# A change to a kernel

A Trainium2 kernel in raw Bass. Each change is traced through the code before it is run; then its result is given, and at the end why.

## The inputs

From the reference program:

~~~python
kernel_name = 'mk_cond_seq_d1_seqx_r2_8b4419'
_drawn_inputs = setup_inputs
def setup_inputs(seed: int=0):
    np.random.seed(seed)
    _w = jnp.asarray
    def _rec_inputs():
        import jax
        import jax.numpy as jnp
        _rk = jax.random.key(seed)
        x = -0.0003929 + 0.9999 * jax.random.normal(jax.random.fold_in(_rk, 1), (4, 1024, 512), jnp.float32)
        _lenS = 1024 - jax.random.randint(jax.random.fold_in(_rk, 7), (4,), 0, max(1, 1024 // 4) + 1, jnp.int32)
        _lenS2 = 1024 - jax.random.randint(jax.random.fold_in(_rk, 8), (4,), 0, max(1, 1024 // 4) + 1, jnp.int32)
        cond_256 = -0.0209273 + 1.04763 * jax.random.normal(jax.random.fold_in(_rk, 11), (4, 128), jnp.float32)
        return (x, cond_256)
    x, cond_256 = _rec_inputs()
    def _L0_cond_setup():
        import jax, jax.numpy as jnp
        import numpy as np
        EPS = 1e-06
        def act_quant(x):
            scale = 127.0 / jnp.clip(jnp.max(jnp.abs(x), axis=-1, keepdims=True), 1e-05, None)
            return jnp.clip(jnp.round(x * scale), -128.0, 127.0) / scale
        def weight_quant(w):
            scale = 1.0 / jnp.clip(jnp.mean(jnp.abs(w)), 1e-05, None)
            return jnp.clip(jnp.round(w * scale), -1.0, 1.0) / scale
        key = jax.random.key(seed)
        k0, k1, k2, k3, k4 = jax.random.split(key, 5)
        B, S, D, FF, C = (4, 2048, 512, 2048, 128)
        return {'x': jax.random.normal(k0, (B, S, D), jnp.float32), 'cond': jax.random.normal(k1, (B, C), jnp.float32), 'norm_w': jax.random.normal(k2, (D, C), jnp.float32) * 0.02, 'up_w': jax.random.normal(k3, (2 * FF, D), jnp.float32) * 0.02, 'down_w': jax.random.normal(k4, (D, FF), jnp.float32) * 0.02}
    _L0_cond_all = _L0_cond_setup()
    _L0_cond_in = {k: v for k, v in _L0_cond_all.items() if k in ('norm_w', 'up_w', 'down_w')}
    del _L0_cond_all
    return {'x': x, 'cond_256': cond_256, 'L0_cond_norm_w': _L0_cond_in['norm_w'], 'L0_cond_up_w': _L0_cond_in['up_w'], 'L0_cond_down_w': _L0_cond_in['down_w']}
def setup_inputs(seed=0):
    import zlib
    import numpy as np
    out = dict(_drawn_inputs(seed))
    spreads = {}
    factors = {}
    for name, (base, spread) in spreads.items():
        noise = np.random.default_rng([zlib.crc32(name.encode()), seed]).standard_normal(out[name].shape)
        drawn = base * np.exp(spread * noise) if base else spread * noise
        out[name] = jnp.asarray(drawn.astype(out[name].dtype))
    for name, factor in factors.items():
        out[name] = (out[name] * factor).astype(out[name].dtype)
    return out
~~~

## The kernel

This version passes the check below.

~~~python
import math
from contextlib import ExitStack
import concourse.bass as bass
from concourse import mybir
P = 128
ALU = mybir.AluOpType
ACT = mybir.ActivationFunctionType
F32 = mybir.dt.float32
I32 = mybir.dt.int32
FP16 = mybir.dt.float16
BF16 = mybir.dt.bfloat16
AX = mybir.AxisListType
RADD = bass.bass_isa.ReduceOp.add
RMAX = bass.bass_isa.ReduceOp.max
ROUND = 1.5 * 2.0 ** 23
EXPONENT = 0x7F800000
RSQRT_SEED = 0x5F3759DF
W_TOP = 2.0 ** 14
X_TOP = 2.0 ** 10
EPS = 1e-6
QMAX = 127.0
CLIP = 1e-5
def bass_cond_norm_geglu_bitlinear(
    nc: bass.Bass,
    x_rows: bass.AP,
    x_cols: bass.AP,
    cond_t: bass.AP,
    norm_t: bass.AP,
    up_t: bass.AP,
    down_t: bass.AP,
    out: bass.AP,
):
    T, D = x_rows.shape
    NB, _, cols = x_cols.shape
    C, B = cond_t.shape
    J = up_t.shape[0]
    KT = D // P
    TB = T // NB
    TT = TB // P
    WJ = 2 * KT * P
    PER_B = NB // B
    DC = WJ // D
    ND = J // DC
    WS = 4
    XS = 3
    assert C == P and TB == 512 and D == 512 and cols == KT * TB and J == 16 and WJ == DC * D
    x_rows = x_rows.rearrange("(b p i) d -> b p (i d)", p=P, i=TT)
    out = out.rearrange("(b p i) d -> b p (i d)", p=P, i=TT)
    ds = bass.ds
    with ExitStack() as ctx:
        def sb(name, shape, dt):
            return ctx.enter_context(nc.sbuf_tensor(name, shape, dt))
        def sem(name):
            return ctx.enter_context(nc.semaphore(name))
        w_hi = sb("w_hi", [P, J * WJ], FP16)
        w_lo = sb("w_lo", [P, J * WJ], FP16)
        w_unscale = sb("w_unscale", [P, J], F32)
        dw = sb("dw", [P, J * D], BF16)
        w_raw = sb("w_raw", [P, WS, WJ], F32)
        xt_raw = sb("xt_raw", [P, KT * TB], F32)
        xr = sb("xr", [P, XS * TT * D], F32)
        xn = sb("xn", [P, 2, TB], F32)
        x_hi = sb("x_hi", [P, 2 * KT * TB], FP16)
        x_lo = sb("x_lo", [P, 2 * KT * TB], FP16)
        g = sb("g", [P, 2, TB], F32)
        h = sb("h", [P, J * TB], F32)
        h_max = sb("h_max", [P, TB], F32)
        scaled = sb("scaled", [P, 2, TB], F32)
        q = sb("q", [P, J * TB], BF16)
        sum_junk = q[:, 0:2 * WJ]
        square_junk = [q[:, 2 * WJ + k * TT * D:2 * WJ + (k + 1) * TT * D] for k in range(2)]
        square_junk.append(w_raw[:, 0, :].bitcast(BF16))
        q_last = w_raw[:].rearrange("p s n -> p (s n)").bitcast(BF16)
        down_sum_raw = xr[:, 2 * TT * D:3 * TT * D].rearrange("p (s n) -> p s n", s=2)
        cond_sb = sb("cond_sb", [P, B], F32)
        norm_sb = scaled[:, 0, :]
        cs_raw = sb("cs_raw", [P, KT * B], F32)
        cs = sb("cs", [P, KT * B], F32)
        cs_unscale = sb("cs_unscale", [P, 1], F32)
        peak = sb("peak", [P, 2], F32)
        peak_all = sb("peak_all", [P, 2], F32)
        p2 = sb("p2", [P, 2], F32)
        cs_scale = sb("cs_scale", [P, 1], F32)
        w_scale = sb("w_scale", [P, 2], F32)
        sumsq = sb("sumsq", [P, TT], F32)
        ms = sb("ms", [P, TT], F32)
        rs = sb("rs", [P, TT], F32)
        rs_t = sb("rs_t", [P, TT], F32)
        row_max = sb("row_max", [P, TT], F32)
        row_rec = sb("row_rec", [P, TT], F32)
        row_scale = sb("row_scale", [P, TT], F32)
        dequant = sb("dequant", [P, TT], F32)
        dequant_last = sb("dequant_last", [P, TT], F32)
        d_sums = sb("d_sums", [P, ND], F32)
        d_sum = sb("d_sum", [P, 1], F32)
        d_total = sb("d_total", [P, 1], F32)
        d_mean = sb("d_mean", [P, 1], F32)
        d_scale = sb("d_scale", [P, 1], F32)
        ident = sb("ident", [P, P], F32)
        ps_u = ctx.enter_context(nc.psum_tensor("ps_u", [P, 4, 512], F32))
        ps_y = ctx.enter_context(nc.psum_tensor("ps_y", [P, 2, 512], F32))
        ps_m = ctx.enter_context(nc.psum_tensor("ps_m", [P, 512], F32))
        ps_s = ctx.enter_context(nc.psum_tensor("ps_s", [P, 512], F32))
        consts_loaded = sem("consts_loaded")
        ident_ready = sem("ident_ready")
        up_loaded = [sem(f"up_loaded{k}") for k in range(WS)]
        down_sum_loaded = [sem("down_sum_loaded0"), sem("down_sum_loaded1")]
        down_loaded = [sem(f"down_loaded{k}") for k in range(WS)]
        xt_loaded = sem("xt_loaded")
        xr_loaded = sem("xr_loaded")
        y_stored = sem("y_stored")
        cs_matmul = sem("cs_matmul")
        cs_step = sem("cs_step")
        cs_peak = sem("cs_peak")
        cs_peak_all = sem("cs_peak_all")
        w_peak = sem("w_peak")
        w_peak_all = sem("w_peak_all")
        w_step = sem("w_step")
        w_scaled = sem("w_scaled")
        w_unscaled = sem("w_unscaled")
        w_hi_ready = sem("w_hi_ready")
        w_ready = sem("w_ready")
        d_summed = sem("d_summed")
        d_sum_ready = sem("d_sum_ready")
        d_total_ready = sem("d_total_ready")
        d_step = sem("d_step")
        d_scale_ready = sem("d_scale_ready")
        d_pass = sem("d_pass")
        dw_ready = sem("dw_ready")
        sumsq_ready = sem("sumsq_ready")
        rs_step = sem("rs_step")
        rs_ready = sem("rs_ready")
        rs_rows = sem("rs_rows")
        xn_ready = sem("xn_ready")
        x_hi_ready = sem("x_hi_ready")
        x_lo_ready = sem("x_lo_ready")
        val_ready = sem("val_ready")
        gate_ready = sem("gate_ready")
        g_ready = sem("g_ready")
        h_abs_ready = sem("h_abs_ready")
        h_ready = sem("h_ready")
        h_max_ready = sem("h_max_ready")
        max_rows = sem("max_rows")
        row_step = sem("row_step")
        scale_ready = sem("scale_ready")
        dequant_ready = sem("dequant_ready")
        scale_rows = sem("scale_rows")
        scaled_ready = sem("scaled_ready")
        q_ready = sem("q_ready")
        round_step = sem("round_step")
        q_act_ready = sem("q_act_ready")
        y_ready = sem("y_ready")
        y_done = sem("y_done")
        CATCH_UP = 4
        SUM_AT = (0, 1, 2, 4, 6, 8, 10, 11)
        def split_at(j):
            return range(j + 2 + (j > CATCH_UP), min(j + 3 + (j >= CATCH_UP), J))
        RS_STEPS = 11
        block = ctx.enter_context(nc.Block())
        @block.sync
        def _(sp):
            def load_up(j, slot):
                sp.dma_start(w_raw[:, slot, :], up_t[j]).then_inc(up_loaded[slot], 16)
            def load_down(chunk, to, loaded):
                sp.dma_start(to, down_t[:, ds(chunk * WJ, WJ)]).then_inc(loaded, 16)
            def load_x(b):
                if not isinstance(b, int) or b >= 1:
                    sp.wait_ge(xn_ready, b * KT)
                sp.dma_start(xt_raw[:], x_cols[b]).then_inc(xt_loaded, 16)
                load_x_rows(b)
            def load_x_rows(b):
                if isinstance(b, int) and b == XS - 1:
                    sp.wait_ge(d_summed, ND)
                if not isinstance(b, int) or b >= XS:
                    sp.wait_ge(y_stored, (b - XS + 1) * TT * 16)
                sp.dma_start(xr[:, ds((b % XS) * (TT * D), TT * D)], x_rows[b]).then_inc(xr_loaded, 16)
            def store_y(b):
                for i in range(TT):
                    sp.wait_ge(y_done, b * TT + i + 1)
                    sp.dma_start(out[b][:, i * D:(i + 1) * D], xr[:, ds((b % XS) * (TT * D) + i * D, D)]).then_inc(y_stored, 16)
            sp.dma_start(cond_sb[:], cond_t).then_inc(consts_loaded, 16)
            sp.dma_start(norm_sb, norm_t).then_inc(consts_loaded, 16)
            load_x_rows(0)
            load_up(0, 0)
            sp.dma_start(xt_raw[:], x_cols[0]).then_inc(xt_loaded, 16)
            for j in range(1, WS):
                load_up(j, j)
            for c in range(2):
                load_down(c, down_sum_raw[:, c, :], down_sum_loaded[c])
            load_x(1)
            with sp.Fori(1, J // WS) as i:
                for k in range(WS):
                    sp.wait_ge(w_ready, WS * i + k - WS + 1)
                    load_up(WS * i + k, k)
                    if k % 2 == 1:
                        c = k // 2
                        sp.wait_ge(d_summed, 2 * i + c - 1)
                        load_down(2 * i + c, down_sum_raw[:, c, :], down_sum_loaded[c])
            load_x(2)
            for c in range(ND):
                if c < WS:
                    sp.wait_ge(w_ready, J - WS + c + 1)
                else:
                    sp.wait_ge(dw_ready, c - WS + 1)
                load_down(c, w_raw[:, c % WS, :], down_loaded[c % WS])
            store_y(0)
            with sp.Fori(XS, NB) as b:
                load_x(b)
                store_y(b - 2)
            store_y(NB - 2)
            store_y(NB - 1)
            sp.wait_ge(y_stored, NB * TT * 16)
        @block.tensor
        def _(pe):
            def up_half(b, j, s, which, as_ready=False):
                bank = ps_u[:, 2 * s + which, :]
                done = (val_ready, gate_ready)[which]
                for kt in range(KT):
                    if as_ready:
                        pe.wait_ge(x_hi_ready, b * KT + kt + 1)
                        pe.wait_ge(x_lo_ready, b * KT + kt + 1)
                    w_at = ds(j * WJ + (which * KT + kt) * P, P)
                    x_at = ds((b % 2) * (KT * TB) + kt * TB, TB)
                    pe.matmul(bank, w_hi[:, w_at], x_hi[:, x_at], start=(kt == 0), stop=False)
                    pe.matmul(bank, w_hi[:, w_at], x_lo[:, x_at], start=False, stop=False)
                    last = pe.matmul(bank, w_lo[:, w_at], x_hi[:, x_at], start=False, stop=(kt == KT - 1))
                last.then_inc(done, 1)
            def gate(b, j, s, first=False, prep=False, as_ready=False):
                n = b * J + j
                if prep:
                    pe.wait_ge(w_ready, j + 1)
                if not first:
                    pe.wait_ge(g_ready, n - 1)
                up_half(b, j, s, 1, as_ready)
            def val(b, j, s, first=False):
                n = b * J + j
                if not first:
                    pe.wait_ge(h_ready, n - 1)
                up_half(b, j, s, 0)
            def turn_max(b):
                pe.wait_ge(h_max_ready, (b + 1) * J)
                if not isinstance(b, int) or b < NB - 1:
                    pe.wait_ge(xn_ready, (b + 2) * KT)
                else:
                    pe.wait_ge(xn_ready, NB * KT)
                for i in range(TT):
                    last = pe.transpose(ps_m[:, i * P:(i + 1) * P], h_max[:, i * P:(i + 1) * P], ident[:])
                last.then_inc(max_rows, 1)
            def spread_scale(b):
                pe.wait_ge(scale_ready, b + 1)
                for i in range(TT):
                    last = pe.transpose(ps_s[:, i * P:(i + 1) * P], row_scale[:, i:i + 1].to_broadcast([P, P]), ident[:])
                last.then_inc(scale_rows, 1)
            def spread_rs(b):
                pe.wait_ge(rs_ready, b + 1)
                if not isinstance(b, int) or b >= 2:
                    pe.wait_ge(scale_ready, b - 1)
                for i in range(TT):
                    last = pe.transpose(ps_m[:, i * P:(i + 1) * P], rs[:, i:i + 1].to_broadcast([P, P]), ident[:])
                last.then_inc(rs_rows, 1)
            def down(b, i, js=range(J)):
                if i >= 2 and js[0] == 0:
                    pe.wait_ge(y_done, b * TT + i - 1)
                for j in js:
                    last = pe.matmul(ps_y[:, i % 2, :], q[:, j * TB + i * P:j * TB + (i + 1) * P],
                                     dw[:, j * D:(j + 1) * D], start=(j == 0), stop=(j == J - 1))
                if js[-1] == J - 1:
                    last.then_inc(y_ready, 1)
            def up_block(b, first=False, last=False):
                gate(b, 0, 0, first, first, as_ready=True)
                if not first:
                    turn_max(b - 1)
                val(b, 0, 0, first)
                if not first:
                    spread_scale(b - 1)
                gate(b, 1, 1, first, first)
                val(b, 1, 1, first)
                with pe.Fori(1, 4) as i:
                    for s in range(2):
                        gate(b, 2 * i + s, s, prep=first)
                        val(b, 2 * i + s, s)
                if not last:
                    spread_rs(b + 1)
                if not first:
                    pe.wait_ge(q_ready, b * J)
                    pe.wait_ge(dw_ready, ND)
                for i in range(4):
                    gate(b, 8 + i, i % 2, prep=first)
                    val(b, 8 + i, i % 2)
                    if not first and not (last and i >= 2):
                        down(b - 1, i)
                with pe.Fori(6, 8) as i:
                    for s in range(2):
                        gate(b, 2 * i + s, s, prep=first)
                        val(b, 2 * i + s, s)
            pe.wait_ge(consts_loaded, 32)
            for kt in range(KT):
                last = pe.matmul(ps_y[:, 0, kt * B:(kt + 1) * B], norm_sb[:, kt * P:(kt + 1) * P], cond_sb[:],
                                 start=True, stop=True)
            last.then_inc(cs_matmul, 1)
            pe.wait_ge(ident_ready, 1)
            spread_rs(0)
            up_block(0, first=True)
            with pe.Fori(1, NB - 1) as b:
                up_block(b)
            up_block(NB - 1, last=True)
            down(NB - 2, 2, range(0, 10))
            turn_max(NB - 1)
            down(NB - 2, 2, range(10, J))
            down(NB - 2, 3, range(0, 5))
            spread_scale(NB - 1)
            down(NB - 2, 3, range(5, J))
            pe.wait_ge(h_ready, NB * J)
            def last_down(j, i):
                return pe.matmul(ps_u[:, i, :], q_last[:, j * TB + i * P:j * TB + (i + 1) * P],
                                 dw[:, j * D:(j + 1) * D], start=(j == 0), stop=(j == J - 1))
            def quantized(j):
                if j % 2 == 0:
                    pe.wait_ge(q_ready, (NB - 1) * J + j // 2 + 1)
                else:
                    pe.wait_ge(q_act_ready, (j + 1) // 2)
            for j in range(J - 4):
                quantized(j)
                for i in range(TT):
                    last_down(j, i)
            for i in range(TT):
                for j in range(J - 4, J):
                    if i == 0:
                        quantized(j)
                    last = last_down(j, i)
                last.then_inc(y_ready, 1)
        @block.scalar
        def _(act):
            def gelu(b, j, s, first=False):
                n = b * J + j
                act.wait_ge(gate_ready, n + 1)
                if isinstance(b, int) and b == 0:
                    act.wait_ge(w_unscaled, j + 1)
                if not first:
                    act.wait_ge(h_max_ready, n - 1)
                act.activation(g[:, s, :], ps_u[:, 2 * s + 1, :], ACT.Gelu,
                               scale=w_unscale[:, ds(j, 1)]).then_inc(g_ready, 1)
            def absolute(b, j, s):
                act.wait_ge(h_ready, b * J + j + 1)
                act.activation(g[:, s, :], h[:, ds(j * TB, TB)], ACT.Abs).then_inc(h_abs_ready, 1)
            def squares(b):
                act.wait_ge(xr_loaded, (b + 1) * 16)
                if not isinstance(b, int) or b >= 1:
                    act.wait_ge(rs_ready, b)
                junk = square_junk[b if isinstance(b, int) and b <= 1 else 2]
                if not isinstance(b, int) or b >= 2:
                    act.wait_ge(dw_ready, ND - WS + 1)
                for i in range(TT):
                    last = act.activation(junk[:, i * D:(i + 1) * D], xr[:, ds((b % XS) * (TT * D) + i * D, D)], ACT.Square,
                                          accum_out=sumsq[:, i:i + 1])
                last.then_inc(sumsq_ready, 1)
            def high(b, kt):
                act.wait_ge(xn_ready, b * KT + kt + 1)
                if not isinstance(b, int) or b >= 2:
                    act.wait_ge(val_ready, (b - 1) * J)
                act.copy(x_hi[:, ds((b % 2) * (KT * TB) + kt * TB, TB)], xn[:, kt % 2, :]).then_inc(x_hi_ready, 1)
            def weight_high(j, slot):
                act.wait_ge(w_scaled, j + 1)
                act.activation(w_hi[:, ds(j * WJ, WJ)], w_raw[:, j % WS, :], ACT.Copy,
                               scale=w_scale[:, slot:slot + 1]).then_inc(w_hi_ready, 1)
            def sum_down(chunk, slot):
                act.wait_ge(down_sum_loaded[slot], (chunk // 2 + 1) * 16)
                if not isinstance(chunk, int) or chunk >= 2:
                    act.wait_ge(d_summed, chunk - 1)
                act.activation(sum_junk[:, slot * WJ:(slot + 1) * WJ], down_sum_raw[:, slot, :], ACT.Abs,
                               accum_out=d_sums[:, ds(chunk, 1)]).then_inc(d_summed, 1)
            squares(0)
            weight_high(0, 0)
            for kt in range(KT):
                high(0, kt)
            weight_high(1, 1)
            for j in range(J):
                for k in split_at(j):
                    weight_high(k, k % 2)
                gelu(0, j, j % 2, first=j < 2)
                absolute(0, j, j % 2)
                if j in SUM_AT:
                    sum_down(SUM_AT.index(j), SUM_AT.index(j) % 2)
                if j == 5:
                    squares(1)
                if 8 <= j < 8 + KT:
                    high(1, j - 8)
            def pair(b, j, s):
                gelu(b, j, s)
                absolute(b, j, s)
            def up_block(b, last=False):
                with act.Fori(0, 2) as i:
                    for s in range(2):
                        pair(b, 2 * i + s, s)
                if not last:
                    squares(b + 1)
                with act.Fori(2, 4) as i:
                    for s in range(2):
                        pair(b, 2 * i + s, s)
                for k in range(4):
                    pair(b, 8 + k, k % 2)
                    if not last:
                        high(b + 1, k)
                with act.Fori(6, 8) as i:
                    for s in range(2):
                        pair(b, 2 * i + s, s)
            with act.Fori(1, NB - 1) as b:
                up_block(b)
            up_block(NB - 1, last=True)
            for j in range(1, J, 2):
                at = slice(j * TB, (j + 1) * TB)
                act.wait_ge(scaled_ready, (NB - 1) * J + j + 1)
                act.activation(h[:, at], h[:, at], ACT.Copy, bias=ROUND).then_inc(round_step, 1)
                act.wait_ge(round_step, (j + 1) // 2)
                act.activation(q_last[:, at], h[:, at], ACT.Copy, bias=-ROUND).then_inc(q_act_ready, 1)
        @block.gpsimd
        def _(pool):
            pool.memset(ident[:], 0.0).then_inc(ident_ready, 1)
            pool.wait_ge(ident_ready, 1)
            pool.affine_select(out=ident[:], in_=ident[:], compare_op=ALU.not_equal, fill=1.0, base=0,
                               pattern=[[-1, P]], channel_multiplier=1).then_inc(ident_ready, 1)
            pool.wait_ge(cs_peak, 1)
            pool.partition_all_reduce(peak_all[:, 0:1], peak[:, 0:1], P, RMAX).then_inc(cs_peak_all, 1)
            def weight_peak_all(j):
                pool.wait_ge(w_peak, j + 1)
                at = slice(j % 2, j % 2 + 1)
                pool.partition_all_reduce(peak_all[:, at], peak[:, at], P, RMAX).then_inc(w_peak_all, 1)
            for j in range(J):
                weight_peak_all(j)
            pool.wait_ge(d_sum_ready, 1)
            pool.partition_all_reduce(d_total[:], d_sum[:], P, RADD).then_inc(d_total_ready, 1)
            pool.wait_ge(d_scale_ready, 1)
            for i in range(ND // 2):
                for s in range(2):
                    c = 2 * i + s
                    raw = w_raw[:, c % WS, :]
                    pool.wait_ge(down_loaded[c % WS], (c // WS + 1) * 16)
                    pool.tensor_scalar(raw, raw, d_scale[:], ROUND, ALU.mult, ALU.add).then_inc(d_pass, 1)
                    pool.wait_ge(d_pass, 2 * c + 1)
                    pool.tensor_scalar(raw, raw, -ROUND, 1.0, ALU.add, ALU.mult).then_inc(d_pass, 1)
                    pool.wait_ge(d_pass, 2 * c + 2)
                    pool.tensor_scalar(dw[:, ds(c * WJ, WJ)], raw, 1.0, -1.0, ALU.min, ALU.max).then_inc(dw_ready, 1)
        @block.vector
        def _(dve):
            def weight_peak(j, slot):
                dve.wait_ge(up_loaded[j % WS], (j // WS + 1) * 16)
                if not isinstance(j, int) or j >= 2:
                    dve.wait_ge(w_peak_all, j - 1)
                dve.tensor_reduce(peak[:, slot:slot + 1], w_raw[:, j % WS, :], AX.X, ALU.max,
                                  apply_absolute_value=True).then_inc(w_peak, 1)
            def power_of_two(slot, step, count, top, scale):
                a, p = peak_all[:, slot:slot + 1], p2[:, slot:slot + 1]
                dve.tensor_scalar(a, a, 2.0 ** -100, 2.0 ** 110, ALU.max, ALU.min).then_inc(step, 1)
                dve.wait_ge(step, count + 1)
                dve.tensor_scalar(p.bitcast(I32), a.bitcast(I32), EXPONENT, None, ALU.bitwise_and).then_inc(step, 1)
                dve.wait_ge(step, count + 2)
                return dve.tensor_scalar(scale.bitcast(I32), p.bitcast(I32), -1.0,
                                         float((254 << 23) + int(math.log2(top)) * (1 << 23)), ALU.mult, ALU.add)
            def weight_scale(j, slot):
                dve.wait_ge(w_peak_all, j + 1)
                power_of_two(slot, w_step, 2 * j, W_TOP, w_scale[:, slot:slot + 1]).then_inc(w_scaled, 1)
                dve.tensor_scalar(w_unscale[:, j:j + 1], p2[:, slot:slot + 1], cs_unscale[:], None,
                                  ALU.mult).then_inc(w_unscaled, 1)
            def weight_low(j, slot):
                dve.wait_ge(w_scaled, j + 1)
                dve.wait_ge(w_hi_ready, j + 1)
                at = ds(j * WJ, WJ)
                dve.scalar_tensor_tensor(out=w_lo[:, at], in0=w_raw[:, j % WS, :], scalar=w_scale[:, slot:slot + 1],
                                         in1=w_hi[:, at], op0=ALU.mult, op1=ALU.subtract).then_inc(w_ready, 1)
            def rsqrt(b):
                base = b * RS_STEPS
                dve.wait_ge(sumsq_ready, b + 1)
                if not isinstance(b, int) or b >= 1:
                    dve.wait_ge(rs_rows, b)
                dve.tensor_scalar(ms[:], sumsq[:], 1.0 / D, EPS, ALU.mult, ALU.add).then_inc(rs_step, 1)
                dve.wait_ge(rs_step, base + 1)
                dve.tensor_scalar(rs_t[:].bitcast(I32), ms[:].bitcast(I32), 1, None,
                                  ALU.logical_shift_right).then_inc(rs_step, 1)
                dve.wait_ge(rs_step, base + 2)
                dve.tensor_scalar(rs[:].bitcast(I32), rs_t[:].bitcast(I32), -1.0, float(RSQRT_SEED),
                                  ALU.mult, ALU.add).then_inc(rs_step, 1)
                dve.wait_ge(rs_step, base + 3)
                for k in range(3):
                    dve.tensor_tensor(rs_t[:], rs[:], rs[:], ALU.mult).then_inc(rs_step, 1)
                    dve.wait_ge(rs_step, base + 3 * k + 4)
                    dve.scalar_tensor_tensor(out=rs_t[:], in0=rs_t[:], scalar=-0.5, in1=ms[:],
                                             op0=ALU.mult, op1=ALU.mult).then_inc(rs_step, 1)
                    dve.wait_ge(rs_step, base + 3 * k + 5)
                    last = dve.scalar_tensor_tensor(out=rs[:], in0=rs_t[:], scalar=1.5, in1=rs[:],
                                                    op0=ALU.add, op1=ALU.mult)
                    if k < 2:
                        last.then_inc(rs_step, 1)
                        dve.wait_ge(rs_step, base + 3 * k + 6)
                    else:
                        last.then_inc(rs_ready, 1)
            def norm(b, kt):
                dve.wait_ge(rs_rows, b + 1)
                dve.wait_ge(xt_loaded, (b + 1) * 16)
                if kt >= 2:
                    dve.wait_ge(x_lo_ready, b * KT + kt - 1)
                elif not isinstance(b, int) or b >= 1:
                    dve.wait_ge(x_lo_ready, b * KT + kt - 1)
                dve.scalar_tensor_tensor(out=xn[:, kt % 2, :], in0=xt_raw[:, kt * TB:(kt + 1) * TB],
                                         scalar=cs[:, ds(kt * B + b // PER_B, 1)], in1=ps_m[:],
                                         op0=ALU.mult, op1=ALU.mult).then_inc(xn_ready, 1)
            def low(b, kt):
                at = ds((b % 2) * (KT * TB) + kt * TB, TB)
                dve.wait_ge(x_hi_ready, b * KT + kt + 1)
                dve.tensor_tensor(x_lo[:, at], xn[:, kt % 2, :], x_hi[:, at], ALU.subtract).then_inc(x_lo_ready, 1)
            def hidden(b, j, s, first=False):
                n = b * J + j
                at = ds(j * TB, TB)
                dve.wait_ge(val_ready, n + 1)
                dve.wait_ge(g_ready, n + 1)
                if not first:
                    dve.wait_ge(scaled_ready, n - J + 1)
                dve.scalar_tensor_tensor(out=h[:, at], in0=ps_u[:, 2 * s, :], scalar=w_unscale[:, ds(j, 1)],
                                         in1=g[:, s, :], op0=ALU.mult, op1=ALU.mult).then_inc(h_ready, 1)
            def peak_of(b, j, s, first=False):
                n = b * J + j
                dve.wait_ge(h_abs_ready, n + 1)
                if isinstance(j, int) and j == 0:
                    if not first:
                        dve.wait_ge(max_rows, b)
                    dve.tensor_copy(h_max[:], g[:, s, :]).then_inc(h_max_ready, 1)
                else:
                    dve.wait_ge(h_max_ready, n)
                    dve.tensor_tensor(h_max[:], g[:, s, :], h_max[:], ALU.max).then_inc(h_max_ready, 1)
            def row_scales(b, dequant=dequant):
                dve.wait_ge(max_rows, b + 1)
                dve.tensor_reduce(row_max[:], ps_m[:].rearrange("p (i n) -> p i n", i=TT), AX.X,
                                  ALU.max).then_inc(row_step, 1)
                dve.wait_ge(row_step, 3 * b + 1)
                dve.tensor_scalar(row_max[:], row_max[:], CLIP, None, ALU.max).then_inc(row_step, 1)
                dve.wait_ge(row_step, 3 * b + 2)
                dve.reciprocal(row_rec[:], row_max[:]).then_inc(row_step, 1)
                dve.wait_ge(row_step, 3 * b + 3)
                dve.tensor_scalar(row_scale[:], row_rec[:], QMAX, None, ALU.mult).then_inc(scale_ready, 1)
                dve.tensor_scalar(dequant[:], row_max[:], 1.0 / QMAX, d_mean[:], ALU.mult,
                                  ALU.mult).then_inc(dequant_ready, 1)
            def quantize(b, t):
                for s in range(2):
                    m = b * J + t + s
                    if isinstance(t, int) and t == 0:
                        dve.wait_ge(scale_rows, b + 1)
                    if not (isinstance(t, int) and t == 0):
                        dve.wait_ge(q_ready, m - 1)
                    dve.tensor_tensor(scaled[:, s, :], h[:, ds((t + s) * TB, TB)], ps_s[:],
                                      ALU.mult).then_inc(scaled_ready, 1)
                for s in range(2):
                    m = b * J + t + s
                    dve.wait_ge(scaled_ready, m + 1)
                    dve.tensor_scalar(q[:, ds((t + s) * TB, TB)], scaled[:, s, :], ROUND, ROUND, ALU.add,
                                      ALU.subtract).then_inc(q_ready, 1)
            def residual(b, i, bank, dequant=dequant):
                at = ds((b % XS) * (TT * D) + i * D, D)
                dve.wait_ge(y_ready, b * TT + i + 1)
                dve.wait_ge(dequant_ready, b + 1)
                dve.scalar_tensor_tensor(out=xr[:, at], in0=bank, scalar=dequant[:, i:i + 1], in1=xr[:, at],
                                         op0=ALU.mult, op1=ALU.add).then_inc(y_done, 1)
            dve.wait_ge(cs_matmul, 1)
            dve.tensor_scalar(cs_raw[:], ps_y[:, 0, 0:KT * B], 1.0, None, ALU.add).then_inc(cs_step, 1)
            dve.wait_ge(cs_step, 1)
            dve.tensor_reduce(peak[:, 0:1], cs_raw[:], AX.X, ALU.max, apply_absolute_value=True).then_inc(cs_peak, 1)
            dve.wait_ge(cs_peak_all, 1)
            power_of_two(0, cs_step, 1, X_TOP, cs_scale[:]).then_inc(cs_step, 1)
            dve.tensor_scalar(cs_unscale[:], p2[:, 0:1], 1.0 / (W_TOP * X_TOP), None, ALU.mult).then_inc(cs_step, 1)
            dve.wait_ge(cs_step, 4)
            dve.tensor_scalar(cs[:], cs_raw[:], cs_scale[:], None, ALU.mult).then_inc(cs_step, 1)
            dve.wait_ge(cs_step, 6)
            weight_peak(0, 0)
            rsqrt(0)
            weight_scale(0, 0)
            norm(0, 0)
            norm(0, 1)
            low(0, 0)
            weight_low(0, 0)
            low(0, 1)
            norm(0, 2)
            norm(0, 3)
            low(0, 2)
            low(0, 3)
            weight_peak(1, 1)
            weight_scale(1, 1)
            weight_peak(2, 0)
            weight_low(1, 1)
            for j in range(J):
                for k in split_at(j):
                    weight_scale(k, k % 2)
                    if k + 1 < J:
                        weight_peak(k + 1, (k + 1) % 2)
                    weight_low(k, k % 2)
                if j >= 1:
                    peak_of(0, j - 1, (j - 1) % 2, first=True)
                hidden(0, j, j % 2, first=True)
                if j == 6:
                    rsqrt(1)
                if j == SUM_AT[-1]:
                    dve.wait_ge(d_summed, ND)
                    dve.tensor_reduce(d_sum[:], d_sums[:], AX.X, ALU.add).then_inc(d_sum_ready, 1)
                if 8 <= j < 8 + KT:
                    norm(1, j - 8)
                    low(1, j - 8)
                if j == SUM_AT[-1] + 1:
                    dve.wait_ge(d_total_ready, 1)
                    dve.tensor_scalar(d_mean[:], d_total[:], 1.0 / (J * P * D), CLIP, ALU.mult,
                                      ALU.max).then_inc(d_step, 1)
                    dve.wait_ge(d_step, 1)
                    dve.reciprocal(d_scale[:], d_mean[:]).then_inc(d_scale_ready, 1)
            peak_of(0, J - 1, (J - 1) % 2, first=True)
            def up_block(b, last=False):
                row_scales(b - 1)
                quantize(b - 1, 0)
                hidden(b, 0, 0)
                quantize(b - 1, 2)
                peak_of(b, 0, 0)
                hidden(b, 1, 1)
                quantize(b - 1, 4)
                peak_of(b, 1, 1)
                with dve.Fori(1, 3) as i:
                    for s in range(2):
                        hidden(b, 2 * i + s, s)
                        quantize(b - 1, 4 * i + 2 * s + 2)
                        peak_of(b, 2 * i + s, s)
                if not last:
                    rsqrt(b + 1)
                hidden(b, 6, 0)
                quantize(b - 1, J - 2)
                peak_of(b, 6, 0)
                hidden(b, 7, 1)
                peak_of(b, 7, 1)
                for k in range(4):
                    hidden(b, 8 + k, k % 2)
                    if not last:
                        norm(b + 1, k)
                        low(b + 1, k)
                    peak_of(b, 8 + k, k % 2)
                    if not (last and k >= 2):
                        residual(b - 1, k, ps_y[:, k % 2, :])
                with dve.Fori(6, 8) as i:
                    for s in range(2):
                        hidden(b, 2 * i + s, s)
                        peak_of(b, 2 * i + s, s)
            with dve.Fori(1, NB - 1) as b:
                up_block(b)
            up_block(NB - 1, last=True)
            row_scales(NB - 1, dequant_last)
            residual(NB - 2, 2, ps_y[:, 0, :])
            for j in range(J):
                at = slice(j * TB, (j + 1) * TB)
                if j == 0:
                    dve.wait_ge(scale_rows, NB)
                dve.tensor_tensor(h[:, at], h[:, at], ps_s[:], ALU.mult).then_inc(scaled_ready, 1)
                if j % 2 == 1:
                    at = slice((j - 1) * TB, j * TB)
                    dve.wait_ge(scaled_ready, (NB - 1) * J + j)
                    dve.tensor_scalar(q_last[:, at], h[:, at], ROUND, ROUND, ALU.add,
                                      ALU.subtract).then_inc(q_ready, 1)
                if j == 3:
                    residual(NB - 2, 3, ps_y[:, 1, :])
            for i in range(TT):
                residual(NB - 1, i, ps_u[:, i, :], dequant_last)
def kernel(x, cond_256, L0_cond_norm_w, L0_cond_up_w, L0_cond_down_w):
    import numpy as _np
    import concourse.bacc as _bacc
    from concourse import mybir as _mybir
    from concourse.bass_utils import run_bass_kernel_spmd as _run
    x = _np.asarray(x)
    up, down = _np.asarray(L0_cond_up_w), _np.asarray(L0_cond_down_w)
    S0, S1, D = x.shape
    FF = down.shape[1]
    TB, KT, J = 512, D // 128, FF // 128
    rows = x.reshape(S0 * S1, D)
    laid = {
        "x_rows": rows,
        "x_cols": rows.reshape(-1, 128, TB // 128, KT, 128).transpose(0, 4, 3, 2, 1).reshape(-1, 128, KT * TB),
        "cond_t": _np.asarray(cond_256).T,
        "norm_t": _np.asarray(L0_cond_norm_w).T,
        "up_t": up.reshape(2, J, 128, KT, 128).transpose(1, 4, 0, 3, 2).reshape(J, 128, 2 * KT * 128),
        "down_t": down.reshape(D, J, 128).transpose(2, 1, 0).reshape(128, J * D),
    }
    nc = _bacc.Bacc("TRN2", target_bir_lowering=False, num_devices=1)
    arrays, args = {}, []
    for name, a in laid.items():
        a = _np.ascontiguousarray(a)
        arrays[f"in_{name}_dram"] = a
        args.append(nc.dram_tensor(f"in_{name}_dram", a.shape, _mybir.dt.from_np(a.dtype), kind="ExternalInput").ap())
    args.append(nc.dram_tensor("out_0_dram", rows.shape, _mybir.dt.float32, kind="ExternalOutput").ap())
    bass_cond_norm_geglu_bitlinear(nc, *args)
    r = _run(nc, [arrays], core_ids=[0])
    return r.results[0]["out_0_dram"].reshape(x.shape)
~~~

## The check

Each version is built for the chip and then run in the instruction-level simulator with its race detector on. The run must end, and the outputs must be finite and agree with the reference within bounds. A version can fail by a data race, a semaphore race, a deadlock, NaN or inf, wrong values, a read of memory that it has not written, or a refusal by the build. The simulator fills memory that was never written with NaN and refuses most reads of bytes that still belong to an earlier tile.

## Change 1, to the kernel above

~~~diff
--- before.py
+++ after.py
@@ -128,6 +128,7 @@
         d_pass = sem("d_pass")
         dw_ready = sem("dw_ready")
         sumsq_ready = sem("sumsq_ready")
+        sumsq_dve_ready = sem("sumsq_dve_ready")
         rs_step = sem("rs_step")
         rs_ready = sem("rs_ready")
         rs_rows = sem("rs_rows")
@@ -151,8 +152,8 @@
         q_act_ready = sem("q_act_ready")
         y_ready = sem("y_ready")
         y_done = sem("y_done")
-        CATCH_UP = 4
-        SUM_AT = (0, 1, 2, 4, 6, 8, 10, 11)
+        CATCH_UP = 5
+        SUM_AT = (0, 1, 2, 4, 5, 7, 9, 10)
         def split_at(j):
             return range(j + 2 + (j > CATCH_UP), min(j + 3 + (j >= CATCH_UP), J))
         RS_STEPS = 11
@@ -178,10 +179,10 @@
                 for i in range(TT):
                     sp.wait_ge(y_done, b * TT + i + 1)
                     sp.dma_start(out[b][:, i * D:(i + 1) * D], xr[:, ds((b % XS) * (TT * D) + i * D, D)]).then_inc(y_stored, 16)
+            load_x_rows(0)
+            load_up(0, 0)
             sp.dma_start(cond_sb[:], cond_t).then_inc(consts_loaded, 16)
             sp.dma_start(norm_sb, norm_t).then_inc(consts_loaded, 16)
-            load_x_rows(0)
-            load_up(0, 0)
             sp.dma_start(xt_raw[:], x_cols[0]).then_inc(xt_loaded, 16)
             for j in range(1, WS):
                 load_up(j, j)
@@ -350,7 +351,7 @@
                 junk = square_junk[b if isinstance(b, int) and b <= 1 else 2]
                 if not isinstance(b, int) or b >= 2:
                     act.wait_ge(dw_ready, ND - WS + 1)
-                for i in range(TT):
+                for i in range(TT // 2 if isinstance(b, int) and b == 0 else TT):
                     last = act.activation(junk[:, i * D:(i + 1) * D], xr[:, ds((b % XS) * (TT * D) + i * D, D)], ACT.Square,
                                           accum_out=sumsq[:, i:i + 1])
                 last.then_inc(sumsq_ready, 1)
@@ -381,7 +382,7 @@
                 absolute(0, j, j % 2)
                 if j in SUM_AT:
                     sum_down(SUM_AT.index(j), SUM_AT.index(j) % 2)
-                if j == 5:
+                if j == 3:
                     squares(1)
                 if 8 <= j < 8 + KT:
                     high(1, j - 8)
@@ -419,13 +420,14 @@
             pool.wait_ge(ident_ready, 1)
             pool.affine_select(out=ident[:], in_=ident[:], compare_op=ALU.not_equal, fill=1.0, base=0,
                                pattern=[[-1, P]], channel_multiplier=1).then_inc(ident_ready, 1)
-            pool.wait_ge(cs_peak, 1)
-            pool.partition_all_reduce(peak_all[:, 0:1], peak[:, 0:1], P, RMAX).then_inc(cs_peak_all, 1)
             def weight_peak_all(j):
                 pool.wait_ge(w_peak, j + 1)
                 at = slice(j % 2, j % 2 + 1)
                 pool.partition_all_reduce(peak_all[:, at], peak[:, at], P, RMAX).then_inc(w_peak_all, 1)
-            for j in range(J):
+            weight_peak_all(0)
+            pool.wait_ge(cs_peak, 1)
+            pool.partition_all_reduce(peak_all[:, 1:2], peak[:, 1:2], P, RMAX).then_inc(cs_peak_all, 1)
+            for j in range(1, J):
                 weight_peak_all(j)
             pool.wait_ge(d_sum_ready, 1)
             pool.partition_all_reduce(d_total[:], d_sum[:], P, RADD).then_inc(d_total_ready, 1)
@@ -470,6 +472,8 @@
             def rsqrt(b):
                 base = b * RS_STEPS
                 dve.wait_ge(sumsq_ready, b + 1)
+                if isinstance(b, int) and b == 0:
+                    dve.wait_ge(sumsq_dve_ready, 1)
                 if not isinstance(b, int) or b >= 1:
                     dve.wait_ge(rs_rows, b)
                 dve.tensor_scalar(ms[:], sumsq[:], 1.0 / D, EPS, ALU.mult, ALU.add).then_inc(rs_step, 1)
@@ -558,18 +562,24 @@
                 dve.wait_ge(dequant_ready, b + 1)
                 dve.scalar_tensor_tensor(out=xr[:, at], in0=bank, scalar=dequant[:, i:i + 1], in1=xr[:, at],
                                          op0=ALU.mult, op1=ALU.add).then_inc(y_done, 1)
+            dve.wait_ge(xr_loaded, 16)
+            for i in range(TT // 2, TT):
+                x_tile = xr[:, i * D:(i + 1) * D]
+                last = dve.scalar_tensor_tensor(out=square_junk[0][:, i * D:(i + 1) * D], in0=x_tile, scalar=1.0,
+                                                in1=x_tile, op0=ALU.mult, op1=ALU.mult, accum_out=sumsq[:, i:i + 1])
+            last.then_inc(sumsq_dve_ready, 1)
+            rsqrt(0)
+            weight_peak(0, 0)
             dve.wait_ge(cs_matmul, 1)
             dve.tensor_scalar(cs_raw[:], ps_y[:, 0, 0:KT * B], 1.0, None, ALU.add).then_inc(cs_step, 1)
             dve.wait_ge(cs_step, 1)
-            dve.tensor_reduce(peak[:, 0:1], cs_raw[:], AX.X, ALU.max, apply_absolute_value=True).then_inc(cs_peak, 1)
+            dve.tensor_reduce(peak[:, 1:2], cs_raw[:], AX.X, ALU.max, apply_absolute_value=True).then_inc(cs_peak, 1)
             dve.wait_ge(cs_peak_all, 1)
-            power_of_two(0, cs_step, 1, X_TOP, cs_scale[:]).then_inc(cs_step, 1)
-            dve.tensor_scalar(cs_unscale[:], p2[:, 0:1], 1.0 / (W_TOP * X_TOP), None, ALU.mult).then_inc(cs_step, 1)
+            power_of_two(1, cs_step, 1, X_TOP, cs_scale[:]).then_inc(cs_step, 1)
+            dve.tensor_scalar(cs_unscale[:], p2[:, 1:2], 1.0 / (W_TOP * X_TOP), None, ALU.mult).then_inc(cs_step, 1)
             dve.wait_ge(cs_step, 4)
             dve.tensor_scalar(cs[:], cs_raw[:], cs_scale[:], None, ALU.mult).then_inc(cs_step, 1)
             dve.wait_ge(cs_step, 6)
-            weight_peak(0, 0)
-            rsqrt(0)
             weight_scale(0, 0)
             norm(0, 0)
             norm(0, 1)
@@ -593,15 +603,15 @@
                 if j >= 1:
                     peak_of(0, j - 1, (j - 1) % 2, first=True)
                 hidden(0, j, j % 2, first=True)
-                if j == 6:
+                if j == 4:
                     rsqrt(1)
-                if j == SUM_AT[-1]:
+                if j == SUM_AT[-1] + 1:
                     dve.wait_ge(d_summed, ND)
                     dve.tensor_reduce(d_sum[:], d_sums[:], AX.X, ALU.add).then_inc(d_sum_ready, 1)
                 if 8 <= j < 8 + KT:
                     norm(1, j - 8)
                     low(1, j - 8)
-                if j == SUM_AT[-1] + 1:
+                if j == SUM_AT[-1] + 2:
                     dve.wait_ge(d_total_ready, 1)
                     dve.tensor_scalar(d_mean[:], d_total[:], 1.0 / (J * P * D), CLIP, ALU.mult,
                                       ALU.max).then_inc(d_step, 1)
~~~

### Trace

1. Hunks in order.
 - New semaphore `sumsq_dve_ready`.
 - `CATCH_UP` 4→5 and a new `SUM_AT`: order of weight splits and down sums.
 - sync: `load_x_rows(0)` and `load_up(0, 0)` go ahead of the two `consts_loaded` loads.
 - scalar: `squares(0)` covers i = 0, 1 only; `squares(1)` moves from j == 5 to j == 3.
 - gpsimd: `weight_peak_all(0)` precedes the cs reduce, which now uses column 1 of `peak`/`peak_all`.
 - vector: `rsqrt(0)` also waits on `sumsq_dve_ready`; two squares with `accum_out` are added for i = 2, 3; `rsqrt(0)` and `weight_peak(0, 0)` move ahead of the cs work; the cs work uses column 1; `rsqrt(1)` goes to j == 4, and `d_sum` and `d_mean` go to `SUM_AT[-1] + 1` = 11 and `+ 2` = 12.

2. Split schedule. `split_at(j)` with CATCH_UP 5 gives j = 0..4 → {2}..{6}, j = 5 → {7, 8}, j = 6 → {9}, j = 12 → {15}, j = 13 onward → empty. Every k from 2 to 15 appears once, in order, on both ScalarE and VectorE. k = 8 runs at j = 5, before `hidden(0, 8)`. Nothing is skipped.

3. Do the loads deadlock with the new `SUM_AT`? Up 12 is issued in trip i = 3, after trip i = 2's `sp.wait_ge(d_summed, 2 * i + c - 1)` at k = 3, which is d_summed >= 4. The fourth sum runs at j = 4, while `weight_peak(12)` runs at j = 8. Sum 4 at j = 5 needs chunk 4, loaded after up 9, which needs w_ready >= 6; `weight_low(5)` runs at j = 3. Sum 5 at j = 7 needs w_ready >= 8 (j = 5) and d_summed >= 4. Sum 6 at j = 9 needs w_ready >= 10 (j = 6) and d_summed >= 5. Sum 7 at j = 10 needs w_ready >= 12 (j = 8) and d_summed >= 6 (j = 7). VectorE waits for 8 at j = 11. Each need comes from an earlier trip.

4. Column 1 for cs. Could `weight_peak(1, 1)` overwrite `peak[:, 1:2]` while the cs reduce reads it? VectorE passes `dve.wait_ge(cs_peak_all, 1)` first, so that read is over. `cs_step` counts 1, then 2 and 3 inside `power_of_two(1, ...)`, 4 for the scale, 5 for the unscale, 6 for `cs`; the waits at 4 and 6 match. `p2[:, 1:2]` is next written in `weight_scale(1, 1)`, after the wait at 6. On Pool, `weight_peak_all(0)` needs w_peak 1, which VectorE raises before `cs_peak`, so both queues agree on order.

5. New VectorE squares. `dve.wait_ge(xr_loaded, 16)` covers the load of `xr` slot 0. Junk columns for i = 2, 3 are disjoint from ScalarE's i = 0, 1, as are the `sumsq` columns. `last.then_inc(sumsq_dve_ready, 1)` sits on the second instruction; ScalarE and VectorE queues are strict FIFO, and `rsqrt(0)` waits for it. Both inputs are SBUF with the same start partition, hence the same quadrant. The Trainium skill does not say how `accum_out` combines for this instruction; the kernel intends a sum, and nothing printed contradicts it.

6. `squares(1)` at j == 3 writes `sumsq` after `act.wait_ge(rs_ready, b)` with b = 1, so the earlier read is finished. `load_x(1)` needs only xn_ready >= 4, from the preamble. `rsqrt(1)` at VectorE j == 4 follows ScalarE's j = 3 work, which waits on nothing VectorE does after that point.

7. Load order. PE still waits `consts_loaded` 32 before reading `norm_sb` and `cond_sb`. The two semaphores of the moved loads are dedicated to those buffers. No byte overlap arises.

8. The moved `rsqrt(0)`: which waits did its old place carry, and who relied on them? Formerly it came after `dve.wait_ge(cs_peak_all, 1)`. That increment was attached to a Pool instruction issued after `affine_select` on `ident`. Its consumer is PE: `pe.wait_ge(ident_ready, 1)`, then `spread_rs(0)`, which waits `rs_ready` >= 1 and transposes with `ident[:]`.

9. What does `ident_ready` >= 1 prove? `pool.memset(ident[:], 0.0).then_inc(ident_ready, 1)` makes it 1. Pool then waits for 1, and `pool.affine_select(out=ident[:], ...)` writes the diagonal and makes it 2. PE's threshold of 1 therefore covers only the memset. The finished identity used to reach PE through Pool's later reduce, `cs_peak_all`, VectorE's `rsqrt(0)` and `rs_ready`.

10. Is another link left in the new order? `rsqrt(0)` needs `sumsq_ready` 1 (ScalarE, from `xr_loaded`), `sumsq_dve_ready` 1 (VectorE, from `xr_loaded`) and its own `rs_step` values. For b = 0 the `rs_rows` wait is not emitted. No Pool increment occurs in that chain. PE's earlier waits are `consts_loaded` 32 (DMA) and `ident_ready` 1 (memset). `weight_peak(0, 0)` and the cs work now come after `rsqrt(0)`. So the `affine_select` write of `ident` and the PE read of `ident` in the first transposes have no ordering edge.

11. Could duration hide it? The select would normally finish long before x has loaded and been squared, so values may well be right. Still, the skill's architecture overview says the engines run in parallel and synchronize only through semaphores, so a likely lead in time is no edge. The wait for 1 has a unique meeting increment, because Pool itself waits for 1 before the second, so this is a race on data rather than on the semaphore.

12. Weighing: the remaining places (schedule, column 1, squares split, loads) close. One fault stands, certain in the dependency graph on every schedule: the removed `cs_peak_all` wait ahead of `rsqrt(0)` was the only order between `affine_select` on `ident` and PE's first `spread_rs(0)`. The forecast is that the race detector reports an SBUF data race on `ident`. The lesser doubt is the summing meaning of `accum_out`, which would show only later as wrong values.

Verdict before the run: it fails with a data race (chance of passing: 7 in 100).

### Result

The version failed with a data race.

~~~text
RaceCondition: Single-core race (core 0)
READ(ident) without proper synchronization with prior op WRITE(ident) which is Pool instruction #7, but this READ is only synchronized with Pool instructions through #5.
Prior Instruction I-2958 :  PL TensorScalarAffineSelect out=[dt.float32@ident_set:[[128, 128], [1, 128]]] in=[R[Pool_val_1065353216_2959], dt.float32@ident_set:[[128, 128], [1, 128]]] base=0 pattern=[[-1, 128]] channel_multiplier=1 compare_op=AluOpType.not_equal fill_value=nan  update:S[ident_ready]++1
Current Instruction I-271 :  PE Matmult wait:S[rs_ready]>=1 out=[dt.float32@ps_m_set:[[512, 128], [1, 128]]] in=[dt.float32@ident_set:[[128, 128], [1, 128]], dt.float32@rs_set:[[4, 128], [0, 128]]] start_tensor_calc=True stop_tensor_calc=True is_transpose=True tile_size=(128, 128) tile_position=(0, 0) 
~~~

## Trying a fix

Steps 8 to 10 found this: the message's READ of `ident` is PE's I-271 in `spread_rs(0)`, released by `rs_ready` >= 1; the WRITE is Pool instruction #7, the `affine_select`. PE must itself wait for that write's increment, the second on `ident_ready`.

~~~diff
--- before.py
+++ after.py
@@ -300,5 +300,5 @@
                                  start=True, stop=True)
             last.then_inc(cs_matmul, 1)
-            pe.wait_ge(ident_ready, 1)
+            pe.wait_ge(ident_ready, 2)
             spread_rs(0)
             up_block(0, first=True)
~~~

The count 2 is reached only when `affine_select` completes, so every PE transpose follows the finished identity. Pool needs nothing from PE before that increment, so no deadlock arises, and no third increment exists. The moved `rsqrt(0)` keeps its place. What remains is what the early stop hid: chiefly whether `accum_out` on the two VectorE squares gives a sum, which would show as wrong values. Chance of passing: 84 in 100.

The patched version passed the check.

The patched version passes, so the order for `ident` and the moved squares hold in the simulator; it was not run on a chip. The patch cures the fault and takes back no line of the change. "PE must itself wait" is too strong: before the change, the order reached PE through `cs_peak_all` and `rs_ready`.

## Why change 1 failed

A wait for a count orders a reader after the instructions whose increments that count needs and after whatever those were ordered behind, but not by itself after a later instruction of the same engine: here 1 on `ident_ready` covers the `memset`, not the `affine_select`. The rule comes from the skill's overview (engines run in parallel and order only through semaphores) and from the code. Before the change, `dve.wait_ge(cs_peak_all, 1)` ahead of `rsqrt(0)` ordered PE's read of `ident`; the change moved `rsqrt(0)` ahead of that wait. On a chip too, nothing in the changed code guarantees that the `affine_select` is done before PE's first transposes.

The trace in hindsight. Steps 8 to 10 decided it, and they hold. Step 5 left the meaning of `accum_out` open. The patched version passes with those squares in place, so in the simulator the outputs computed from those sums agree with the reference within bounds; that settles nothing about a chip.

To carry over. When work is moved ahead of a wait on another engine's semaphore, list what later instructions gained through that wait, directly or through other engines. Check that each reader is still ordered after the last write to its buffer, by its own threshold or by another chain of waits; a threshold that counts only the first of several increments does not give that order by itself.
